# Top-k sparse and linear attention with gated operator selection and output projection

A Trainium2 kernel in raw Bass, and a series of changes to it. Each change is traced through the code, then its result is given.

The kernel runs a software pipeline over batches, with `it` from -2 to B + 1 and eight units per iteration, and spreads it over the sync, Pool, vector, scalar and tensor queues. For each unit the tensor engine forms scores in `score_ps`, the vector engine finds the largest entries, the scalar engine writes exponentials into `e`, and the Pool and scalar engines share the `below` tiles that mark entries under the twelfth largest. `turn` transposes `e` with the marked entries pushed far below zero, the scalar engine's Relu stores the result in `kept`, and `product` multiplies it with `v_aug` into the single bank `pv_ps`. That bank is reused in turn for attention output, row sums, `osT` and the final projection. Order between the queues comes from counting semaphores, most of whose thresholds are computed from the iteration and unit.

## The inputs

The reference program's inputs, by name, type and shape:

~~~text
L0_attn_x: float32 [32, 256, 128]
L0_attn_Wqkv: float32 [384, 128]
L0_attn_bqkv: float32 [384]
L0_attn_q_gamma: float32 [8]
L0_attn_q_beta: float32 [8]
L0_attn_k_gamma: float32 [8]
L0_attn_k_beta: float32 [8]
L0_attn_alpha: float32 [16]
L0_attn_Wproj: float32 [128, 128]
L0_attn_bproj: float32 [128]
L0_ffn_W: float32 [8, 128, 128]
L0_ffn_b: float32 [8, 128]
L0_ffn_logits: float32 [8]
L0_ffn_u: float32 [8]
~~~

## The kernel

This version passes the check below. Parts that the changes do not touch are left out, as marked.

~~~python
from contextlib import ExitStack
import numpy as np
import concourse.bass as bass
from concourse import mybir
F32 = mybir.dt.float32
BF16 = mybir.dt.bfloat16
ALU = mybir.AluOpType
ACT = mybir.ActivationFunctionType
AX_X = mybir.AxisListType.X
P = 128
H = 16
D = 8
C = H * D
N = 256
NT = N // P
TOPK = max(1, int(N * 0.05))
LN_EPS = 1e-5
SUM_EPS = 1e-8
SHARE_MIN = 1e-20
Z_EPS = 1e-6
SIDE_SCALE = float(np.float32(D) ** -0.25)
UNITS = H // 2
TILES = 4
QUADS = H // 4
VW = 32
VA = D + 1
REMOVED = -1.0
HUGE = float(2 ** 40)
PARTS = 3
SLOTS = [(0, 0), (0, 1), (0, 2), (1, 0), (1, 1), (1, 2), (2, 0), (2, 1)]
SLOTS_OF = ((slice(0, 3), slice(3, 6), slice(6, 8)), (slice(0, 8, 3), slice(1, 8, 3), slice(2, 8, 3)))
ROWS = len(SLOTS) * D
POOL_TILES = (3, 2, 3, 3, 4, 3, 2, 2)
POOL_SUM = sum(POOL_TILES)
POOL_UPTO = tuple(sum(POOL_TILES[:v]) for v in range(UNITS + 1))
RING = 8
FIRST = 4
XRING = 4
STEPS = 5
GROUPS = 2 * NT * H
def wait(engine, semaphore, value):
    if isinstance(value, int) and value <= 0:
        return None
    return engine.wait_ge(semaphore, value)
def wait_alone(engine, semaphore, value, passed):
    w = wait(engine, semaphore, value)
    if w is not None:
        w.then_inc(passed, 1)
def build(nc, x, Wqkv, bqkv, q_gamma, q_beta, k_gamma, k_beta, alpha, Wproj, bproj, W, bW, logits, u, y):
    B = x.shape[0]
    OPS = W.shape[0]
# ... lines 52 to 55 left out
    scratch = nc.dram_tensor("part_slots", (2, H * ROWS, N), BF16, kind="Internal").ap()
    x_t = x.rearrange("b (t p) c -> b p t c", p=P)
    y_t = y.rearrange("b (t p) c -> b p t c", p=P)
    def exists(batch):
        return not isinstance(batch, int) or 0 <= batch < B
    with ExitStack() as ctx:
        def sb(name, shape, dt=F32):
            return ctx.enter_context(nc.sbuf_tensor(name, shape, dt))
        def ps(name, shape, dt=F32):
            return ctx.enter_context(nc.psum_tensor(name, shape, dt))
        def sem(name):
            return ctx.enter_context(nc.semaphore(name))
# ... lines 68 to 124 left out
        qfT = sb("qfT", [P, N])
        over = sb("over", [P, 3 * NT * H, VA])
        over_log = sb("over_log", [P, 3 * NT * H])
        over_rec = sb("over_rec", [P, 3 * NT * H])
        sums_sb, lin_raw = over[:, 0:NT * H], over[:, NT * H:2 * NT * H]
        k_sum = over[:, 2 * NT * H:, D]
        sums_rec, lin_rec, k_rec = (over_rec[:, i * NT * H:(i + 1) * NT * H] for i in range(3))
        lin = sb("lin", [P, 2, NT, C])
        x_res = sb("x_res", [P, NT, C])
        top = sb("top", [P, 2, TILES, 9])
        drop = sb("drop", [P, 2, TILES, 9])
        e8 = sb("e8", [P, 2, TILES, 8])
        next8 = sb("next8", [P, RING, TILES, 8])
        rest = sb("rest", [P, TILES, N])
        e = sb("e", [P, RING, TILES, N])
        below = sb("below", [P, RING, TILES, N], BF16)
        kept = sb("kept", [P, 4, 2, NT, N])
        z = sb("z", [P, 2, NT, H])
        oT = sb("oT", [P, 2, QUADS // 2, 2, N])
        o_sparse = sb("o_sparse", [P, NT, C])
        osT = sb("osT", [P, N])
        out_sb = sb("out_sb", [P, NT, C])
        score_ps = ps("score_ps", [P, 2, 2, NT, N])
        turn_ps = ps("turn_ps", [P, 2, NT, N])
        pv_ps = ps("pv_ps", [P, 512])
        work_ps = ps("work_ps", [P, 512])
        names = """wqk_loaded wvp_loaded bq_loaded gb_loaded gate_loaded ops_loaded even_x_loaded odd_x_loaded res_loaded y_stored
            pool_const pool_step gather_ready ident_ready setup_p setup_q gate_step
            wqk_copied w_vpT wvp_copied wqk_ready bqk_ready gb_ready gate_diff gate_logs mix_ready wv_ready bv_ready head_ready bout_ready
            scores_ready top_ready rest_ready next_ready drop_ready e8_ready waits_passed
            exp_done below_pool below_act turn_ready turn_copied pv_ready pv_copied
            x_stats x_mean rsqrt_step rsqrt_ready newton xn_ready
            w_xT xT_copied w_qk_ready sq_ready sq_step raw_ready ss_ready
            n_step qkn_ready w_qkT w_rest part_ready slots_written first_loaded slots_loaded
            dmax_ready dsub_ready dexp_ready ksum_step ksum_ready over_logs over_ready feat_ready
            w_v_ready v_copied w_kv kv_ready w_qfT qfT_copied w_lin lin_copied lin_ready
            w_turn sums_copied eps_ready osp_ready w_osT osT_copied w_out y_ready""".split()
        s = {n: sem(n) for n in names}
        x_loaded = (s["even_x_loaded"], s["odd_x_loaded"])
        block = ctx.enter_context(nc.Block())
        def iterations(engine, body):
            for it in range(-2, B + 2):
                body(it, it % 2, it % XRING)
        @block.sync
        def _(sp):
            sp.dma_start(x_sb[:, 0], x_t[0]).then_inc(x_loaded[0], 16)
# ... lines 171 to 183 left out
            def store(it):
                if exists(it - 2):
                    wait_alone(sp, s["y_ready"], it - 1, s["waits_passed"])
                    sp.dma_start(y_t[it - 2], out_sb[:]).then_inc(s["y_stored"], 16)
            def body(it, par, xr):
                nxt = 1 - par
                if exists(it + 3) and not (isinstance(it, int) and it < -1):
                    wait_alone(sp, s["xn_ready"], NT * (it + 2), s["waits_passed"])
                    sp.dma_start(x_sb[:, nxt], x_t[it + 3]).then_inc(x_loaded[nxt], 16)
                if exists(it - 2):
                    wait_alone(sp, s["y_ready"], it - 2, s["waits_passed"])
                    sp.dma_start(x_res[:], x_t[it - 2]).then_inc(s["res_loaded"], 16)
                if exists(it + 1):
                    wait_alone(sp, s["first_loaded"], 32 * (it + 1), s["waits_passed"])
                    wait_alone(sp, s["slots_loaded"], 32 * (it + 1), s["waits_passed"])
                    for p in range(PARTS):
                        wait_alone(sp, s["part_ready"], PARTS * (it + 1) + p + 1, s["waits_passed"])
                        for side in range(2):
                            slots = SLOTS_OF[side][p]
                            n = len(range(len(SLOTS))[slots])
                            dst = scratch[side].rearrange("(c s) n -> c s n", c=C)[:, slots]
                            sp.dma_start(dst, part[:, p, side, :].unsqueeze(1).to_broadcast([P, n, N])).then_inc(
                                s["slots_written"], 16)
                    wait_alone(sp, s["slots_written"], 16 * 2 * PARTS * (it + 2), s["waits_passed"])
                    wait_alone(sp, s["scores_ready"], UNITS * it, s["waits_passed"])
                    for units, loaded in ((slice(0, FIRST), "first_loaded"), (slice(FIRST, UNITS), "slots_loaded")):
                        for side, dst in enumerate((q_slots, k_slots)):
                            sp.dma_start(dst[:, nxt, units],
                                         scratch[side].rearrange("(g p) n -> p g n", p=P)[:, units]).then_inc(
                                             s[loaded], 16)
                store(it)
# ... lines 215 to 217 left out
        def _(pool):
            def select(out, op, fill, base_, pattern, mult, n):
                pool.wait_ge(s["pool_step"], n)
                return nc.gpsimd.affine_select(out=out, in_=out, compare_op=op, fill=fill, base=base_,
                                               pattern=pattern, channel_multiplier=mult)
# ... lines 223 to 226 left out
            nc.gpsimd.memset(ones_row[:], 1.0).then_inc(s["pool_const"], 1)
            nc.gpsimd.memset(ones3[:], 1.0).then_inc(s["gather_ready"], 1)
            nc.gpsimd.memset(v_aug[:], 0.0).then_inc(s["pool_step"], 1)
            select(minus_huge[:], ALU.not_equal, -HUGE, 0, [[-1, P]], 1, 4).then_inc(s["pool_const"], 1)
            select(own_head[:], ALU.is_ge, 0.0, 0, [[-D, H], [0, VA]], 1, 4).then_inc(s["pool_step"], 1)
            select(own_head[:], ALU.is_ge, 0.0, D - 1, [[D, H], [0, VA]], -1, 5).then_inc(s["pool_const"], 1)
            for par in range(2):
                nc.gpsimd.memset(v_aug[:, par, :, :, D:VA], 1.0).then_inc(s["pool_const"], 1)
            nc.gpsimd.memset(top[:], 0.0).then_inc(s["pool_const"], 1)
            nc.gpsimd.memset(eps_row[:], 0.0).then_inc(s["pool_step"], 1)
# ... lines 237 to 240 left out
            used = gather[:].rearrange("p (j e) -> p j e", e=VA)
            select(used, ALU.not_equal, 1.0, 0, [[-VW, 4], [-1, VA]], 1, 7).then_inc(s["gather_ready"], 1)
            select(minus_one[:], ALU.not_equal, -1.0, 0, [[-1, P]], 1, 8).then_inc(s["gather_ready"], 1)
            pool.wait_ge(s["pool_const"], 7)
            gb = gamma[:].rearrange("p a h d -> p (a h d)")
            bb = beta[:].rearrange("p a h d -> p (a h d)")
            def halves(ap):
                return ap.rearrange("p (t f) -> p t f", t=NT)
            def heads(ap):
                return ap.rearrange("p (g d) -> p g d", d=D)
            def spread(ap):
                return ap.unsqueeze(2).to_broadcast([P, NT * 2 * H, D])
            def refine(it):
                lo = 0 if exists(it + 1) else GROUPS
                hi = GROUPS + NT if exists(it + 2) else GROUPS
                n = STEPS * (it + 2)
                v, r, half, out = (rsqrt[:, i, lo:hi] for i in range(4))
                pool.wait_ge(s["rsqrt_ready"], 2 * (it + 3))
                nc.gpsimd.tensor_tensor(half, half, v, ALU.mult).then_inc(s["newton"], 1)
                wait_alone(pool, s["newton"], n + 1, s["waits_passed"])
                nc.gpsimd.tensor_scalar(half, half, -1.0, 1.5, ALU.mult, ALU.add).then_inc(s["newton"], 1)
                pool.wait_ge(s["newton"], n + 2)
                nc.gpsimd.tensor_tensor(out, r, half, ALU.mult).then_inc(s["newton"], 1)
            def shift(it):
                n = STEPS * (it + 2)
                pool.wait_ge(s["newton"], n + 3)
                nc.gpsimd.tensor_tensor(x_shift[:, 0], moments[:, GROUPS:, 0], rsqrt[:, 3, GROUPS:],
                                        ALU.mult).then_inc(s["newton"], 1)
                wait_alone(pool, s["newton"], n + 4, s["waits_passed"])
                nc.gpsimd.tensor_scalar(x_shift[:, 1], x_shift[:, 0], -1.0, None, ALU.mult).then_inc(s["newton"], 1)
            def normalise(it, n):
                if n == 0:
                    pool.wait_ge(s["raw_ready"], it + 2)
                    pool.wait_ge(s["newton"], STEPS * (it + 2) + 3)
                    nc.gpsimd.tensor_tensor(heads(qk_a[:]), heads(qk_raw[:]), spread(rsqrt[:, 3, 0:GROUPS]),
                                            ALU.mult).then_inc(s["n_step"], 1)
                else:
                    pool.wait_ge(s["n_step"], 2 * (it + 1) + n)
                    dst, src, other, op, done = (
                        (qk_b, qk_a, gb, ALU.mult, "n_step"), (qkn, qk_b, bb, ALU.add, "qkn_ready"))[n - 1]
                    nc.gpsimd.tensor_tensor(halves(dst[:]), halves(src[:]),
                                            other.unsqueeze(1).to_broadcast([P, NT, 2 * C]),
                                            op).then_inc(s[done], 1)
            step = [0]
            def setup(ins):
                step[0] += 1
                ins.then_inc(s["setup_q"], 1)
                pool.wait_ge(s["setup_q"], step[0])
            def stage_shares():
                pool.wait_ge(s["gb_loaded"], 16 * 4)
                for i in range(2):
                    for dst, src in ((gamma, gamma_in), (beta, beta_in)):
                        nc.gpsimd.tensor_scalar(dst[:, i], src[:, i].unsqueeze(1).to_broadcast([P, H, D]), SIDE_SCALE, None,
                                                ALU.mult).then_inc(s["gb_ready"], 1)
                wait_alone(pool, s["mix_ready"], 1, s["waits_passed"])
                cols = slice(2 * C, 3 * C)
                row = b_row[:, cols]
# ... lines 298 to 310 left out
                setup(nc.gpsimd.tensor_tensor(total, total, r1, ALU.add))
                nc.gpsimd.tensor_tensor(bias3[:, cols], total, r2, ALU.add).then_inc(s["bv_ready"], 1)
                pool.wait_ge(s["wvp_copied"], 1)
                v4 = w_v[:].rearrange("p (h d) -> p h d", d=D)
                nc.gpsimd.tensor_tensor(v4, v4, mix[:, 3, :].unsqueeze(2).to_broadcast([P, H, D]),
                                        ALU.mult).then_inc(s["wv_ready"], 1)
                nc.gpsimd.tensor_scalar(eps_ident[:], ident[:], SUM_EPS, None, ALU.mult).then_inc(s["eps_ready"], 1)
            def body(it, par, xr):
                nxt = 1 - par
                for u_ in range(UNITS):
# ... lines 321 to 323 left out
                    if exists(it):
                        q = u_ % 2
                        wait(pool, s["e8_ready"], g - 1)
                        wait_alone(pool, s["top_ready"], TILES * (g + 1), s["waits_passed"])
                        nc.gpsimd.tensor_tensor(drop[:, q], top[:, q], top[:, q, :, 1:2].to_broadcast(
                            [P, TILES, 9]), ALU.subtract).then_inc(s["drop_ready"], 1)
                    if u_ == 0 and it >= 0 and exists(it + 1):
                        pool.wait_ge(s["sq_ready"], it + 2)
                        src = qk_sq[:].rearrange("p (g d) -> p g d", d=D)
                        for i, (dst, w) in enumerate(((sq_half[:], 4), (sq_quarter[:], 2),
                                                      (moments[:, 0:GROUPS, 1:2], 1))):
                            if i:
                                pool.wait_ge(s["sq_step"], 2 * it + i)
                            nc.gpsimd.tensor_tensor(dst, src[:, :, 0:w], src[:, :, w:2 * w], ALU.add).then_inc(
                                s["sq_step" if i < 2 else "ss_ready"], 1)
                            src = dst
                    if u_ == 4 and it >= -1 and exists(it + 2):
                        shift(it)
                    if u_ == 2 and it >= 0 and exists(it + 1):
                        normalise(it, 1)
                    if u_ == 3 and it >= 0 and exists(it + 1):
                        normalise(it, 2)
                    if exists(it if u_ >= 2 else it - 1):
                        r = (u_ - 2) % RING
                        for t in range(POOL_TILES[r]):
                            wait_alone(pool, s["next_ready"], TILES * (g - 2) + t + 1, s["waits_passed"])
                            nc.gpsimd.tensor_scalar(below[:, r, t, :], e[:, r, t, :],
                                                    next8[:, r, t, TOPK - 9:TOPK - 8], None,
                                                    ALU.is_lt).then_inc(s["below_pool"], 1)
                    if u_ == 1 and it >= 0 and (exists(it + 1) or exists(it + 2)):
                        refine(it)
                    if u_ == 1 and it >= 0 and exists(it + 1):
                        normalise(it, 0)
                    if u_ == 3 and it >= 0 and exists(it + 1):
                        pool.wait_ge(s["dmax_ready"], it + 2)
                        nc.gpsimd.tensor_tensor(heads(d_sub[:]), heads(qkn[:]), spread(d_max[:]),
                                                ALU.subtract).then_inc(s["dsub_ready"], 1)
                    if u_ == 0 and exists(it - 1):
                        pool.wait_ge(s["over_ready"], it + 1)
                        nc.gpsimd.tensor_tensor(lin[:, nxt].rearrange("p t (h d) -> p (t h) d", d=D),
                                                lin_raw[:, :, 0:D],
                                                lin_rec.unsqueeze(2).to_broadcast([P, NT * H, D]),
                                                ALU.mult).then_inc(s["lin_ready"], 1)
                    if u_ == 4 and it >= -1 and exists(it + 2):
                        pool.wait_ge(s["newton"], STEPS * (it + 3))
                        wait(pool, s["w_xT"], it + 3)
                        for t in range(NT):
                            nc.gpsimd.tensor_scalar(xn[:, t], x_sb[:, par, t], rsqrt[:, 3, GROUPS + t:GROUPS + t + 1],
                                                    x_shift[:, 1, t:t + 1], ALU.mult, ALU.add).then_inc(s["xn_ready"], 1)
                    if u_ == 5 and exists(it + 1):
                        pool.wait_ge(s["dexp_ready"], it + 2)
                        src = qk_exp[:, nxt, :, 1, :].rearrange("p t (h d) -> p t h d", d=D)
                        for i, (dst, w) in enumerate(((k_half[:], 4), (k_quarter[:], 2),
# ... lines 377 to 379 left out
                            dst = dst.rearrange("p (t h) w -> p t h w", t=NT)
                            nc.gpsimd.tensor_tensor(dst, src[:, :, :, 0:w], src[:, :, :, w:2 * w], ALU.add).then_inc(
                                s["ksum_step" if i < 2 else "ksum_ready"], 1)
                            src = dst
# ... lines 384 to 398 left out
        def _(dve):
            step = [0]
            def setup(ins):
                step[0] += 1
                ins.then_inc(s["setup_p"], 1)
                dve.wait_ge(s["setup_p"], step[0])
# ... lines 405 to 417 left out
            def newton(cols, n):
                v, r, half, out = (rsqrt[:, i, cols] for i in range(4))
                dve.wait_ge(s["rsqrt_ready"], 2 * (n // STEPS + 1))
                nc.vector.tensor_tensor(half, half, v, ALU.mult).then_inc(s["newton"], 1)
                alone(s["newton"], n + 1)
                nc.vector.tensor_scalar(half, half, -1.0, 1.5, ALU.mult, ALU.add).then_inc(s["newton"], 1)
                dve.wait_ge(s["newton"], n + 2)
                nc.vector.tensor_tensor(out, r, half, ALU.mult).then_inc(s["newton"], 1)
            def stage_weights():
                dve.wait_ge(s["bq_loaded"], 16)
# ... lines 428 to 453 left out
                setup(nc.vector.reciprocal(mix[:, 2, :], mix[:, 1, :]))
                nc.vector.tensor_scalar(mix[:, 3, :], mix[:, 2, :], SHARE_MIN, None, ALU.max).then_inc(s["mix_ready"], 1)
                alone(s["mix_ready"], 1)
                setup(nc.vector.tensor_scalar(mix[:, 4, :], mix[:, 2, :], -1.0, 1.0, ALU.mult, ALU.add))
                setup(nc.vector.reciprocal(mix[:, 5, :], mix[:, 3, :]))
                setup(nc.vector.tensor_tensor(mix[:, 6, :], mix[:, 4, :], mix[:, 5, :], ALU.mult))
            def stage_squares():
                dve.wait_ge(s["sq_ready"], 1)
                nc.vector.tensor_reduce(moments[:, 0:GROUPS, 1], qk_sq[:].rearrange("p (g d) -> p g d", d=D), AX_X, ALU.add).then_inc(
                    s["ss_ready"], 1)
            def stage_normalise():
                newton(slice(0, GROUPS + NT), STEPS)
                def heads(ap):
                    return ap.rearrange("p (g d) -> p g d", d=D)
                def halves(ap):
                    return ap.rearrange("p (t f) -> p t f", t=NT)
                def spread(ap):
                    return ap.unsqueeze(2).to_broadcast([P, NT * 2 * H, D])
# ... lines 472 to 479 left out
                nc.vector.tensor_tensor(halves(qkn[:]), halves(qk_b[:]), beta[:].rearrange(
                    "p a h d -> p (a h d)").unsqueeze(1).to_broadcast([P, NT, 2 * C]), ALU.add).then_inc(
                        s["qkn_ready"], 1)
                dve.wait_ge(s["qkn_ready"], 1)
                nc.vector.tensor_reduce(d_max[:], heads(qkn[:]), AX_X, ALU.max).then_inc(s["dmax_ready"], 1)
                dve.wait_ge(s["dmax_ready"], 1)
                nc.vector.tensor_tensor(heads(d_sub[:]), heads(qkn[:]), spread(d_max[:]), ALU.subtract).then_inc(
# ... lines 487 to 499 left out
            def stage_select():
                dve.wait_ge(s["ops_loaded"], 16 * 3)
                for dst, src, n in ((w_sel, w_ops, P), (b_sel, b_ops, PARTS)):
                    setup(nc.vector.tensor_tensor(src[:], src[:], gate[0:n, 8, :].unsqueeze(2).to_broadcast([n, OPS, C]),
                                                  ALU.mult))
                    setup(nc.vector.tensor_tensor(src[:, 0:4], src[:, 0:4], src[:, 4:8], ALU.add))
                    setup(nc.vector.tensor_tensor(src[:, 0:2], src[:, 0:2], src[:, 2:4], ALU.add))
                    setup(nc.vector.tensor_tensor(dst[:], src[:, 0], src[:, 1], ALU.add))
            def stage_out_bias():
                setup(nc.vector.tensor_tensor(b_out[:], b_out[:], b_sel[:], ALU.add))
                in_parts(b_out[:], slice(3 * C, 4 * C)).then_inc(s["bout_ready"], 1)
            def alone(semaphore, value):
                wait_alone(dve, semaphore, value, s["waits_passed"])
            def body(it, par, xr):
                nxt = 1 - par
                def largest(g, q, t):
                    alone(s["scores_ready"], g + 1)
                    nc.vector.max(top[:, q, t, 1:9], score_ps[:, q, t // 2, t % 2, :]).then_inc(s["top_ready"], 1)
                def remove(u_, t):
                    g1 = it * UNITS + u_ - 1
                    wait(dve, s["next_ready"], TILES * (g1 - 1) + t + 1)
                    alone(s["e8_ready"], g1 + 1)
                    nc.vector.match_replace(rest[:, t, :], e8[:, (u_ - 1) % 2, t, :], e[:, (u_ - 1) % RING, t, :],
                                            REMOVED).then_inc(s["rest_ready"], 1)
                def following(u_, t):
                    alone(s["rest_ready"], TILES * (it * UNITS + u_ - 1) + t + 1)
                    nc.vector.max(next8[:, (u_ - 1) % RING, t, :], rest[:, t, :]).then_inc(s["next_ready"], 1)
# ... lines 527 to 588 left out
        def _(act):
# ... lines 590 to 595 left out
            def stage_gate():
                act.wait_ge(s["gate_diff"], 1)
                act.wait_ge(s["gate_loaded"], 16 * 3)
                nc.scalar.activation(gate[:, 9, :], gate[:, 3, :], ACT.Exp,
                                     accum_out=gate[:, 5, 0:1]).then_inc(s["gate_step"], 1)
                nc.scalar.activation(gate[:, 10, :], gate[:, 1, :], ACT.Ln).then_inc(s["gate_step"], 1)
                nc.scalar.activation(mix[:, 1, :], mix[:, 0, :], ACT.Exp, scale=-1.0).then_inc(s["gate_logs"], 1)
                act.wait_ge(s["gate_step"], 2)
                nc.scalar.activation(gate[:, 5, 1:2], gate[:, 5, 0:1], ACT.Ln)
                nc.scalar.activation(gate[:, 6, :], gate[:, 10, :], ACT.Ln, scale=-1.0).then_inc(s["gate_logs"], 1)
# ... lines 606 to 624 left out
            def over_range(it):
                first = 0 if exists(it - 1) else 1 if exists(it) else 2
                last = 3 if exists(it + 1) else 2 if exists(it) else 1
                return first * NT * H, last * NT * H
            def body(it, par, xr):
                nxt = 1 - par
                for u_ in range(UNITS):
# ... lines 632 to 634 left out
                    if exists(it if u_ >= 4 else it - 1):
                        wait(act, s["pv_ready"], it * QUADS + (u_ - 8) // 2 + 1)
                        act.wait_ge(s["turn_ready"], g - 3)
                        nc.scalar.activation(kept[:, u_ % 4], turn_ps[:], ACT.Relu).then_inc(s["turn_copied"], 1)
                    if u_ == 7 and it >= -1 and (exists(it + 1) or exists(it) or exists(it - 1)):
                        wait(act, s["lin_ready"], it)
# ... lines 641 to 644 left out
                    if u_ == 1 and exists(it - 2):
                        act.wait_ge(s["w_osT"], it - 1)
                        nc.scalar.copy(osT[:], pv_ps[:, 0:N]).then_inc(s["osT_copied"], 1)
                    if u_ == 1 and (exists(it + 1) or exists(it + 2)):
                        rsqrt_steps(it)
# ... lines 650 to 664 left out
                    if exists(it):
                        act.wait_ge(s["drop_ready"], g + 1)
                        if u_ == 0:
                            wait(act, s["w_turn"], it - 1)
                        wait(act, s["turn_ready"], g - RING + 1)
                        for t in range(TILES):
                            nc.scalar.activation(e[:, u_ % RING, t, :], score_ps[:, u_ % 2, t // 2, t % 2, :], ACT.Exp,
                                                 bias=drop[:, u_ % 2, t, 0:1],
                                                 accum_out=z[:, par, t % 2, 2 * u_ + t // 2:2 * u_ + t // 2 + 1]
                                                 ).then_inc(s["exp_done"], 1)
                        nc.scalar.activation(e8[:, u_ % 2], drop[:, u_ % 2, :, 1:9], ACT.Exp).then_inc(s["e8_ready"], 1)
                    if exists(it if u_ >= 2 else it - 1):
                        r = (u_ - 2) % RING
                        act.wait_ge(s["next_ready"], TILES * (g - 1))
                        for t in range(POOL_TILES[r], TILES):
                            nc.scalar.activation(below[:, r, t, :], e[:, r, t, :], ACT.Relu, scale=-1.0,
                                                 bias=next8[:, r, t, TOPK - 9:TOPK - 8]).then_inc(s["below_act"], 1)
                    if u_ in (0, 4) and exists(it - 1):
                        act.wait_ge(s["pv_ready"], it * QUADS + (u_ - 6) // 2 + 1)
                        if u_ == 0:
                            wait(act, s["w_turn"], it - 2)
                        nc.scalar.copy(oT[:, nxt, u_ // 4].rearrange("p a n -> p (a n)"), pv_ps[:]).then_inc(
                            s["pv_copied"], 1)
                    if u_ == 5 and exists(it - 1):
                        act.wait_ge(s["w_turn"], it)
                        wait(act, s["osp_ready"], it - 1)
                        nc.scalar.copy(sums_sb.rearrange("p g e -> p (g e)"), pv_ps[:, 0:NT * H * VA]).then_inc(
                            s["sums_copied"], 1)
                    if u_ == 0 and exists(it):
# ... lines 694 to 705 left out
                    if u_ == 3 and exists(it - 2):
                        act.wait_ge(s["w_out"], it - 1)
                        wait(act, s["y_stored"], 16 * (it - 2))
                        nc.scalar.copy(out_sb[:], pv_ps[:, 0:NT * C].rearrange("p (t c) -> p t c", t=NT)).then_inc(
                            s["y_ready"], 1)
                    if u_ == 5 and it == -2:
# ... lines 712 to 735 left out
                    if (it, u_) == (-2, 7):
                        act.wait_ge(s["w_vpT"], 1)
                        nc.scalar.copy(w_v[:], pv_ps[:, 0:C])
                        nc.scalar.copy(w_proj[:], pv_ps[:, C:2 * C]).then_inc(s["wvp_copied"], 1)
            iterations(act, body)
        @block.tensor
        def _(pe):
# ... lines 743 to 748 left out
            def body(it, par, xr):
                nxt = 1 - par
                def scores(u_):
# ... lines 752 to 755 left out
                    if v_ == FIRST:
                        pe.wait_ge(s["slots_loaded"], 32 * (it + 1))
                    wait_alone(pe, s["exp_done"], TILES * (g1 - 1), s["waits_passed"])
                    for t in range(TILES):
                        hh, nt = t // 2, t % 2
# ... lines 761 to 764 left out
                def turn(u_):
                    g2 = it * UNITS + u_ - 4
                    r = (u_ - 4) % RING
                    batch = it if u_ >= 4 else it - 1
                    pe.wait_ge(s["below_pool"], POOL_SUM * batch + POOL_UPTO[r + 1])
                    wait(pe, s["below_act"], (UNITS * TILES - POOL_SUM) * batch + TILES * (r + 1) - POOL_UPTO[r + 1])
                    wait(pe, s["turn_copied"], g2)
                    for hh in range(2):
                        for nt in range(NT):
                            t = 2 * hh + nt
                            for mc in range(NT):
                                dst = turn_ps[:, hh, mc, nt * P:(nt + 1) * P]
                                keys = slice(mc * P, (mc + 1) * P)
                                mm(dst, e[:, r, t, keys], ident[:], start=True, stop=False, is_transpose=True)
                                last = mm(dst, below[:, r, t, keys], minus_huge[:], start=False, stop=True)
                    last.then_inc(s["turn_ready"], 1)
                def product(u_):
                    quad = it * QUADS + (u_ - 6) // 2
                    side = par if u_ >= 6 else nxt
                    q = (u_ - 6) // 2 % 4
                    half = 1 - q % 2
                    pe.wait_ge(s["turn_copied"], 2 * (quad + 1))
                    wait(pe, s["pv_copied"], quad // 2)
                    if u_ == 6:
                        wait(pe, s["sums_copied"], it)
                    if u_ == 2 and exists(it - 2):
                        pe.wait_ge(s["osT_copied"], it - 1)
                    if u_ == 4 and exists(it - 2):
                        pe.wait_ge(s["y_ready"], it - 1)
                    for mc in range(NT):
                        for j in range(4):
                            v_ = 2 * q + j // 2
                            last = mm(pv_ps[32 * j:32 * (j + 1), half * N:(half + 1) * N], v_aug[:, side, mc, 4 * q + j, :],
                                      kept[:, v_ % 4, j % 2, mc, :], start=(mc == 0), stop=(mc == NT - 1),
                                      tile_position=(0, 32 * j))
                    last.then_inc(s["pv_ready"], 1)
                def sums():
                    pe.wait_ge(s["pv_copied"], QUADS // 2 * it)
                    for t in range(NT):
                        for q in range(QUADS):
                            at = (t * QUADS + q) * 4 * VA
                            mm(pv_ps[:, at:at + 4 * VA], oT[:, nxt, q // 2, 1 - q % 2, t * P:(t + 1) * P], gather[:],
                               start=(t == 0 and q == 0), stop=False, skip_group_check=True)
                    if it == 1:
                        pe.wait_ge(s["eps_ready"], 1)
                    for t in range(NT):
                        over_t = pv_ps[:, t * H * VA:(t + 1) * H * VA].rearrange("p (h e) -> p h e", e=VA)[:, :, D]
                        last = mm(over_t, eps_ident[:], z[:, nxt, t, :], start=False, stop=True, skip_group_check=True)
                    last.then_inc(s["w_turn"], 1)
                def remainder(p):
                    pe.wait_ge(s["part_ready"], PARTS * (it + 1) + p + 1)
                    mm(work_ps[:], minus_one[:], part[:, p].rearrange("p a n -> p (a n)"), start=False,
                       stop=True, skip_group_check=True).then_inc(s["w_rest"], 1)
                def early(u_):
# ... lines 819 to 823 left out
                            pe.wait_ge(s["v_copied"], it + 1)
                        for t in range(NT):
                            last = nc.tensor.transpose(work_ps[:, t * P:(t + 1) * P], qk_exp[:, par, t, 0, :], ident[:])
                        last.then_inc(s["w_qfT"], 1)
                    if u_ == 1 and exists(it - 2):
                        pe.wait_ge(s["osp_ready"], it - 1)
                        pe.wait_ge(s["lin_ready"], it - 1)
                        pe.wait_ge(s["pv_copied"], QUADS // 2 * it - 1 if exists(it - 1) else QUADS // 2 * B)
                        for t in range(NT):
                            dst = pv_ps[:, t * P:(t + 1) * P]
                            mm(dst, o_sparse[:, t, :], ident[:], start=True, stop=False, is_transpose=True)
                            last = mm(dst, lin[:, par, t, :], ident[:], start=False, stop=True, is_transpose=True)
                        last.then_inc(s["w_osT"], 1)
                    if u_ == 3 and exists(it - 2):
                        pe.wait_ge(s["osT_copied"], it - 1)
                        pe.wait_ge(s["bout_ready"], 1)
                        pe.wait_ge(s["res_loaded"], 16 * (it - 1))
                        for t in range(NT):
                            dst = pv_ps[:, t * C:(t + 1) * C]
                            mm(dst, ident[:], x_res[:, t, :], start=True, stop=False)
                            mm(dst, xnT[:, (xr - 2) % XRING, t * P:(t + 1) * P], w_sel[:], start=False, stop=False)
                            mm(dst, ones3[:], bias3[:, 3 * C:4 * C], start=False, stop=False)
                            last = mm(dst, osT[:, t * P:(t + 1) * P], w_proj[:], start=False, stop=True)
                        last.then_inc(s["w_out"], 1)
                    if u_ == 5 and exists(it + 1):
                        remainder(1)
                    if u_ == 6 and exists(it + 1):
                        if it == -1:
                            pe.wait_ge(s["wv_ready"], 1)
                            pe.wait_ge(s["bv_ready"], 1)
                        pe.wait_ge(s["part_ready"], PARTS * (it + 2))
                        for t in range(NT):
                            dst = work_ps[:, t * C:(t + 1) * C]
                            mm(dst, xnT[:, (xr + 1) % XRING, t * P:(t + 1) * P], w_v[:], start=True, stop=False)
                            last = mm(dst, ones3[:], bias3[:, 2 * C:3 * C], start=False, stop=True)
                        last.then_inc(s["w_v_ready"], 1)
                    if u_ == 7 and exists(it + 2):
                        pe.wait_ge(s["xT_copied"], it + 4)
                        if it == -2:
                            pe.wait_ge(s["wqk_ready"], 1)
                            pe.wait_ge(s["pool_const"], 7)
                            pe.wait_ge(s["gather_ready"], 3)
                        for t in range(NT):
                            dst = work_ps[:, t * 2 * C:(t + 1) * 2 * C]
                            mm(dst, xnT[:, (xr + 2) % XRING, t * P:(t + 1) * P], w_qk[:], start=True, stop=False)
                            if it == -2 and t == 0:
                                pe.wait_ge(s["bqk_ready"], 1)
                            last = mm(dst, ones3[:], bias3[:, 0:2 * C], start=False, stop=True)
                        last.then_inc(s["w_qk_ready"], 1)
                def late(u_):
                    if u_ == 1 and exists(it):
                        pe.wait_ge(s["qfT_copied"], it + 1)
                        pe.wait_ge(s["feat_ready"], it + 1)
                        for t in range(NT):
                            mm(work_ps[:, 0:H * VA], k_feat[:, t, :], v_aug[:, par, t, :, 0:VA],
                               start=(t == 0), stop=False)
                        last = mm(work_ps[:, 0:H * VA], ones_row[:], eps_row[:].rearrange("o h e -> o (h e)"),
# ... lines 881 to 907 left out
                def other_weights():
                    pe.wait_ge(s["wvp_loaded"], 16 * 2)
                    for i in range(2):
                        last = nc.tensor.transpose(pv_ps[:, i * P:(i + 1) * P], w_in[:, 2 + i, :], ident[:])
                    last.then_inc(s["w_vpT"], 1)
# ... lines 913 to 926 left out
_NAMES = ["L0_attn_x", "L0_attn_Wqkv", "L0_attn_bqkv", "L0_attn_q_gamma", "L0_attn_q_beta", "L0_attn_k_gamma",
          "L0_attn_k_beta", "L0_attn_alpha", "L0_attn_Wproj", "L0_attn_bproj", "L0_ffn_W", "L0_ffn_b",
          "L0_ffn_logits", "L0_ffn_u"]
def kernel(**inputs):
# ... lines 931 to 934 left out
    for name in _NAMES:
        a = np.ascontiguousarray(inputs[name])
        arrays[f"in_{name}"] = a
        args.append(nc.dram_tensor(f"in_{name}", a.shape, mybir.dt.from_np(a.dtype), kind="ExternalInput").ap())
    shape = arrays["in_L0_attn_x"].shape
    args.append(nc.dram_tensor("out_y", shape, F32, kind="ExternalOutput").ap())
# ... lines 941 to 944 left out
~~~

## The check

Each version is built for the chip and then run in the instruction-level simulator with its race detector on. The run must end, and the outputs must be finite and agree with the reference within bounds. A version can fail by a data race (a PSUM bank conflict among them), a semaphore race, a deadlock, NaN or inf, wrong values, a read of memory that it has not written, or a refusal by the build. The simulator fills memory that was never written with NaN and refuses most reads of bytes that still belong to an earlier tile.

## Change 1, to the kernel above

~~~diff
--- before.py
+++ after.py
@@ -30,7 +30,7 @@
 SLOTS = [(0, 0), (0, 1), (0, 2), (1, 0), (1, 1), (1, 2), (2, 0), (2, 1)]
 SLOTS_OF = ((slice(0, 3), slice(3, 6), slice(6, 8)), (slice(0, 8, 3), slice(1, 8, 3), slice(2, 8, 3)))
 ROWS = len(SLOTS) * D
-POOL_TILES = (3, 2, 3, 3, 4, 3, 2, 2)
+POOL_TILES = (3, 2, 4, 3, 4, 3, 3, 2)
 POOL_SUM = sum(POOL_TILES)
 POOL_UPTO = tuple(sum(POOL_TILES[:v]) for v in range(UNITS + 1))
 RING = 8
@@ -337,8 +337,6 @@
                             nc.gpsimd.tensor_tensor(dst, src[:, :, 0:w], src[:, :, w:2 * w], ALU.add).then_inc(
                                 s["sq_step" if i < 2 else "ss_ready"], 1)
                             src = dst
-                    if u_ == 4 and it >= -1 and exists(it + 2):
-                        shift(it)
                     if u_ == 2 and it >= 0 and exists(it + 1):
                         normalise(it, 1)
                     if u_ == 3 and it >= 0 and exists(it + 1):
@@ -358,6 +356,8 @@
                         pool.wait_ge(s["dmax_ready"], it + 2)
                         nc.gpsimd.tensor_tensor(heads(d_sub[:]), heads(qkn[:]), spread(d_max[:]),
                                                 ALU.subtract).then_inc(s["dsub_ready"], 1)
+                    if u_ == 4 and it >= -1 and exists(it + 2):
+                        shift(it)
                     if u_ == 0 and exists(it - 1):
                         pool.wait_ge(s["over_ready"], it + 1)
                         nc.gpsimd.tensor_tensor(lin[:, nxt].rearrange("p t (h d) -> p (t h) d", d=D),
~~~

The change gives the Pool engine four `below` tiles instead of three in the third slot and three instead of two in the seventh, and moves the Pool's `shift(it)` behind the unit's `below` and `d_sub` work. Two things are to be checked: whether `turn`'s thresholds on `below_pool` and `below_act` cover every tile it reads, and whether `shift` still takes its place in the `newton` count before `xn` reads `x_shift`.

The Pool loop `for t in range(POOL_TILES[r])` adds one to `below_pool` per tile, and the scalar engine's `for t in range(POOL_TILES[r], TILES)` adds one to `below_act`. With the new tuple `POOL_SUM` is 24 and `POOL_UPTO` runs 0, 3, 5, 9, 12, 16, 19, 22, 24. For slot 2 `turn` waits for 24 * batch + 9 and 8 * batch + 12 - 9 = 3; Pool has written 3 + 2 + 4 = 9 tiles and the scalar engine 1 + 2 + 0 = 3. For slot 6 the thresholds are 22 and 28 - 22 = 6, again both running totals. A batch closes at 24 and 8, so every tile is covered.

`shift(it)` runs only at `u_ == 4`, where the one piece of work it crosses is the `below` loop on `below`, `e` and `next8`. With n = `STEPS * (it + 2)` it waits for n + 3 and raises `newton` to n + 4 and n + 5. The `xn` step still stands later under the same guard and waits for `STEPS * (it + 3)`, which is n + 5. It therefore reads a finished `x_shift[:, 1]`.

Verdict: it passes the check.

Result: the version passed the check.

## Change 2, to the kernel above

~~~diff
--- before.py
+++ after.py
@@ -30,7 +30,7 @@
 SLOTS = [(0, 0), (0, 1), (0, 2), (1, 0), (1, 1), (1, 2), (2, 0), (2, 1)]
 SLOTS_OF = ((slice(0, 3), slice(3, 6), slice(6, 8)), (slice(0, 8, 3), slice(1, 8, 3), slice(2, 8, 3)))
 ROWS = len(SLOTS) * D
-POOL_TILES = (3, 2, 3, 3, 4, 3, 2, 2)
+POOL_TILES = (3, 3, 3, 3, 3, 3, 3, 3)
 POOL_SUM = sum(POOL_TILES)
 POOL_UPTO = tuple(sum(POOL_TILES[:v]) for v in range(UNITS + 1))
 RING = 8
@@ -137,6 +137,7 @@
         next8 = sb("next8", [P, RING, TILES, 8])
         rest = sb("rest", [P, TILES, N])
         e = sb("e", [P, RING, TILES, N])
+        gap = sb("gap", [P, 2, TILES, N], BF16)
         below = sb("below", [P, RING, TILES, N], BF16)
         kept = sb("kept", [P, 4, 2, NT, N])
         z = sb("z", [P, 2, NT, H])
@@ -152,7 +153,7 @@
             pool_const pool_step gather_ready ident_ready setup_p setup_q gate_step
             wqk_copied w_vpT wvp_copied wqk_ready bqk_ready gb_ready gate_diff gate_logs mix_ready wv_ready bv_ready head_ready bout_ready
             scores_ready top_ready rest_ready next_ready drop_ready e8_ready waits_passed
-            exp_done below_pool below_act turn_ready turn_copied pv_ready pv_copied
+            exp_done gap_step below_pool below_act turn_ready turn_copied pv_ready pv_copied
             x_stats x_mean rsqrt_step rsqrt_ready newton xn_ready
             w_xT xT_copied w_qk_ready sq_ready sq_step raw_ready ss_ready
             n_step qkn_ready w_qkT w_rest part_ready slots_written first_loaded slots_loaded
@@ -337,19 +338,21 @@
                             nc.gpsimd.tensor_tensor(dst, src[:, :, 0:w], src[:, :, w:2 * w], ALU.add).then_inc(
                                 s["sq_step" if i < 2 else "ss_ready"], 1)
                             src = dst
-                    if u_ == 4 and it >= -1 and exists(it + 2):
-                        shift(it)
                     if u_ == 2 and it >= 0 and exists(it + 1):
                         normalise(it, 1)
                     if u_ == 3 and it >= 0 and exists(it + 1):
                         normalise(it, 2)
                     if exists(it if u_ >= 2 else it - 1):
                         r = (u_ - 2) % RING
-                        for t in range(POOL_TILES[r]):
-                            wait_alone(pool, s["next_ready"], TILES * (g - 2) + t + 1, s["waits_passed"])
-                            nc.gpsimd.tensor_scalar(below[:, r, t, :], e[:, r, t, :],
-                                                    next8[:, r, t, TOPK - 9:TOPK - 8], None,
-                                                    ALU.is_lt).then_inc(s["below_pool"], 1)
+                        half, many = u_ % 2, POOL_TILES[r]
+                        for t in range(many):
+                            pool.wait_ge(s["next_ready"], TILES * (g - 2) + t + 1)
+                            nc.gpsimd.tensor_scalar(gap[:, half, t, :], e[:, r, t, :], -1.0,
+                                                    next8[:, r, t, TOPK - 9:TOPK - 8], ALU.mult,
+                                                    ALU.add).then_inc(s["gap_step"], 1)
+                        pool.wait_ge(s["gap_step"], POOL_SUM * ((g - 2) // UNITS) + POOL_UPTO[r + 1])
+                        nc.gpsimd.tensor_scalar(below[:, r, 0:many], gap[:, half, 0:many], HUGE, 0.0, ALU.min,
+                                                ALU.max).then_inc(s["below_pool"], many)
                     if u_ == 1 and it >= 0 and (exists(it + 1) or exists(it + 2)):
                         refine(it)
                     if u_ == 1 and it >= 0 and exists(it + 1):
@@ -358,6 +361,8 @@
                         pool.wait_ge(s["dmax_ready"], it + 2)
                         nc.gpsimd.tensor_tensor(heads(d_sub[:]), heads(qkn[:]), spread(d_max[:]),
                                                 ALU.subtract).then_inc(s["dsub_ready"], 1)
+                    if u_ == 4 and it >= -1 and exists(it + 2):
+                        shift(it)
                     if u_ == 0 and exists(it - 1):
                         pool.wait_ge(s["over_ready"], it + 1)
                         nc.gpsimd.tensor_tensor(lin[:, nxt].rearrange("p t (h d) -> p (t h) d", d=D),
@@ -787,8 +792,6 @@
                     wait(pe, s["pv_copied"], quad // 2)
                     if u_ == 6:
                         wait(pe, s["sums_copied"], it)
-                    if u_ == 2 and exists(it - 2):
-                        pe.wait_ge(s["osT_copied"], it - 1)
                     if u_ == 4 and exists(it - 2):
                         pe.wait_ge(s["y_ready"], it - 1)
                     for mc in range(NT):
~~~

The change has the Pool engine compute `below` through a new `gap` buffer, sets `POOL_TILES` to three throughout, moves `shift`, and drops `product`'s `osT_copied` wait at `u_ == 2`. Two things are to be checked: whether the `gap_step` and `below_pool` counts match the tiles written when their waiters pass, and whether `product` at `u_ == 2` writes `pv_ps` only when `osT`'s copy cannot be disturbed.

Each unit adds three to `gap_step`, and the clamp waits for `POOL_SUM * ((g - 2) // UNITS) + POOL_UPTO[r + 1]`, which is 24 per earlier batch plus 3 * (r + 1): the running total through its own third tile. The clamp then adds `many` = 3 to `below_pool`, the number `turn` expects for each slot. These counts hold.

At it = 2 the scalar engine's `u_ == 1` step copies `pv_ps[:, 0:N]` into `osT`. `product(2)` has quad = 8 - 2 = 6 and waits for `turn_copied` at 14 and `pv_copied` at 3. The third `pv_copied` comes from the scalar engine's `u_ == 0`. The fourteenth `turn_copied` comes from the `kept` activation at `u_ == 1`, which stands before the `osT` copy. Both waits can pass while that copy still reads.

Here `half` is 1, so the matmuls write columns 256:512. Yet 512 fp32 columns are one 2 KiB bank, and the Trainium skill's PSUM page forbids two engines in one bank and quadrant together, whatever the bytes. The first matmul races with the copy.

Verdict: it fails with a data race.

Result: the version failed with a data race.

~~~text
PsumBankConflict: PSUM bank conflict (core 0): PE WRITE(pv_ps) and the earlier Activation READ(pv_ps) both use PSUM bank 6, partitions 0-31, and nothing orders them: the earlier instruction is Activation instruction #184 and engine PE is only synchronized with Activation instructions through #183. Two engines may not access one 2048-byte PSUM bank within the same 32-partition quadrant at the same time, reads included and whether or not their bytes overlap (here partitions 0-127 on Activation and 0-31 on PE): the bank is one single-ported RAM per partition and the hardware does not arbitrate. On trn2 the NEFF runs to completion and NRT reports TRAINIUM_NC_ERROR_TYPE_PSUM_COLLISION (NRT_EXEC_COMPLETED_WITH_ERR, code 1004), a colliding read can return corrupted data and a colliding Activation or DVE write is mostly dropped; measured for every pairing of a PE write, an Activation read or write and a DVE read or write in one block, clean across quadrants and across banks. Order the two with a semaphore wait, or put them on different banks. (neuron-cc's scheduler fences such pairs, in a pass concourse does not run; Tile serializes the accesses to each PSUM bank.)
[cut]
~~~

## Change 3, to the kernel above

~~~diff
--- before.py
+++ after.py
@@ -836,6 +836,7 @@
                         last.then_inc(s["w_osT"], 1)
                     if u_ == 3 and exists(it - 2):
                         pe.wait_ge(s["osT_copied"], it - 1)
+                        pe.wait_ge(s["pv_copied"], QUADS * it - 1 if exists(it - 1) else QUADS * B)
                         pe.wait_ge(s["bout_ready"], 1)
                         pe.wait_ge(s["res_loaded"], 16 * (it - 1))
                         for t in range(NT):
@@ -862,7 +863,7 @@
                         if it == -2:
                             pe.wait_ge(s["wqk_ready"], 1)
                             pe.wait_ge(s["pool_const"], 7)
-                            pe.wait_ge(s["gather_ready"], 3)
+                            pe.wait_ge(s["gather_ready"], 4)
                         for t in range(NT):
                             dst = work_ps[:, t * 2 * C:(t + 1) * 2 * C]
                             mm(dst, xnT[:, (xr + 2) % XRING, t * P:(t + 1) * P], w_qk[:], start=True, stop=False)
~~~

The change adds a `pv_copied` wait before the output matmuls at `u_ == 3` and raises the tensor engine's first `gather_ready` wait from 3 to 4. Two things are to be checked: whether `pv_copied` can reach `QUADS * it - 1`, or `QUADS * B`, from copies that do not themselves depend on this point, and whether the Pool engine's setup increments `gather_ready` at least four times.

`pv_copied` gains one from the scalar engine's copy at `u_ in (0, 4)`, two per batch. The new wait first runs at it = 2 and asks for `QUADS * it - 1` = 7. Iteration 1 gives counts 1 and 2, and `u_ == 0` of iteration 2 gives 3. The next copy, at `u_ == 4`, waits for `pv_ready` at 8, which `product(4)` raises behind this very wait. Seven cannot come, and `QUADS * B` is twice the 2 * B copies of a run. This is a deadlock of its own, but it lies four iterations in.

The tensor engine meets the other line at it = -2, `u_ == 7`. The Pool setup adds to `gather_ready` with `nc.gpsimd.memset(ones3[:], 1.0)`, with the `select` on `used` and with the `select` on `minus_one`. That straight-line code runs once, so the count ends at 3 and a wait for 4 stays closed. The matmuls behind it never raise `w_qk_ready`, no batch gets queries or keys, and the tensor queue stops there. `y_ready` never comes, so `store` never writes an output: a deadlock.

Verdict: it deadlocks.

Result: the version deadlocked.

~~~text
DeadlockException: Deadlock detected!
simulate(): machine quiescent with 42 timeline(s) still parked — deadlock:
  core 0 I-12274: parked on SemWait { wait: SyncWait { sync_type: semaphore, id: 152, ant_name: Some("w_qk_ready"), wait_mode: sem_ge_imm, wait_value: Some(1), wait_reg: None }, receive_overhead_ns: 8 }
  core 0 I-12275: parked on DeviceAcquire { device: Engine { engine: Activation, component: WAIT_STAGE }, role: OTHER, parts: DeviceParts { mask: 65535, mode: 0 } }
  core 0 I-12277: parked on DeviceAcquire { device: Engine { engine: Activation, component: WAIT_STAGE }, role: OTHER, parts: DeviceParts { mask: 65535, mode: 0 } }
  core 0 I-12278: parked on DeviceAcquire { device: Engine { engine: Activation, component: WAIT_STAGE }, role: OTHER, parts: DeviceParts { mask: 65535, mode: 0 } }
[cut]
~~~

## Change 4, to the kernel above

~~~diff
--- before.py
+++ after.py
@@ -794,12 +794,12 @@
                     for mc in range(NT):
                         for j in range(4):
                             v_ = 2 * q + j // 2
-                            last = mm(pv_ps[32 * j:32 * (j + 1), half * N:(half + 1) * N], v_aug[:, side, mc, 4 * q + j, :],
+                            last = mm(pv_ps[32 * j:32 * (j + 1), 0:N], v_aug[:, side, mc, 4 * q + j, :],
                                       kept[:, v_ % 4, j % 2, mc, :], start=(mc == 0), stop=(mc == NT - 1),
                                       tile_position=(0, 32 * j))
                     last.then_inc(s["pv_ready"], 1)
                 def sums():
-                    pe.wait_ge(s["pv_copied"], QUADS // 2 * it)
+                    pe.wait_ge(s["pv_copied"], QUADS * it)
                     for t in range(NT):
                         for q in range(QUADS):
                             at = (t * QUADS + q) * 4 * VA
~~~

The change makes every `product` write columns `0:N` of `pv_ps` instead of alternating halves, and makes `sums` wait for `QUADS * it` on `pv_copied`. Two things are to be checked: whether both quads of a pair are present in `pv_ps` when the scalar engine copies it whole into `oT`, and whether `pv_copied` reaches `QUADS * it` without needing work that follows `sums`.

The scalar engine's copy into `oT` reads all of `pv_ps[:]`, 512 columns, at `u_ in (0, 4)`. At it = 1, `u_ == 0`, it waits for `pv_ready` at 4 - 3 + 1 = 2: quad 0 from `product(6)` of iteration 0 and quad 1 from `product(0)` of iteration 1. With `half * N:(half + 1) * N`, quad 0 filled columns 256:512 and quad 1 columns 0:256. Now both write `0:N`. Quad 1, with `start=(mc == 0)`, overwrites quad 0, and neither reaches columns 256:512. The setup's `other_weights` transposes also stop at 2 * P = 256. The copy therefore reads columns of `pv_ps` that its quads never wrote.

The `sums` wait holds a second fault. At it = 1 it asks for 4, while iteration 1 supplies copies 1 and 2. The third belongs to `u_ == 0` of iteration 2, behind the scalar engine's `act.wait_ge(s["w_turn"], it)` at `u_ == 5`, and `w_turn` is raised by `sums` itself. That circle would close later: the copy that makes `pv_copied` 1 already performs the unwritten read.

Verdict: it reads memory that it has not written, or goes out of bounds.

Result: the version read memory that it had not written, or went out of bounds.

~~~text
RuntimeError: Attempt to read data for psum tensor pv_ps (id: 3) accessed memory that's partially uninitialized
~~~

## Change 5, on top of change 1

~~~diff
--- before.py
+++ after.py
@@ -787,8 +787,6 @@
                     wait(pe, s["pv_copied"], quad // 2)
                     if u_ == 6:
                         wait(pe, s["sums_copied"], it)
-                    if u_ == 2 and exists(it - 2):
-                        pe.wait_ge(s["osT_copied"], it - 1)
                     if u_ == 4 and exists(it - 2):
                         pe.wait_ge(s["y_ready"], it - 1)
                     for mc in range(NT):
~~~

The change removes the wait on `osT_copied` that `product` made at `u_ == 2` before its matmuls into `pv_ps`. Two things are to be checked: whether the waits that remain keep these matmuls clear of the scalar engine's copy of `pv_ps` into `osT` in every iteration, the last ones included, and whether the `osT_copied` wait at `u_ == 3` still precedes every later use of `osT` and its columns.

`pv_ps` is 512 fp32 columns, 2 KiB, so one PSUM bank. At `u_ == 1` the scalar engine reads `pv_ps[:, 0:N]` into `osT`. In iteration it, `product(2)` has quad = 4 * it - 2, and its remaining waits are `turn_copied` at 8 * it - 2 and `pv_copied` at 2 * it - 1; at it = 2 these are 14 and 3. The scalar engine reaches the first with its `kept` activation at `u_ == 1`, which stands above the `osT` copy, and the second with the `oT` copy at `u_ == 0`. Neither count covers the `osT` copy, in the first such iteration or the last.

`half` is 1, so the matmuls write columns 256:512, starting with partitions 0 to 31. The copy reads columns 0:256 on all 128 partitions. The columns differ, but bank and quadrant are the same, and hardware does not arbitrate two engines there.

The `osT_copied` wait at `u_ == 3` still precedes the matmuls that read `osT` and reuse its columns. It stands after `product(2)`, whose first matmul already races with the copy.

Verdict: it fails with a data race.

Result: the version failed with a data race.

~~~text
PsumBankConflict: PSUM bank conflict (core 0): PE WRITE(pv_ps) and the earlier Activation READ(pv_ps) both use PSUM bank 6, partitions 0-31, and nothing orders them: the earlier instruction is Activation instruction #183 and engine PE is only synchronized with Activation instructions through #182. Two engines may not access one 2048-byte PSUM bank within the same 32-partition quadrant at the same time, reads included and whether or not their bytes overlap (here partitions 0-127 on Activation and 0-31 on PE): the bank is one single-ported RAM per partition and the hardware does not arbitrate. On trn2 the NEFF runs to completion and NRT reports TRAINIUM_NC_ERROR_TYPE_PSUM_COLLISION (NRT_EXEC_COMPLETED_WITH_ERR, code 1004), a colliding read can return corrupted data and a colliding Activation or DVE write is mostly dropped; measured for every pairing of a PE write, an Activation read or write and a DVE read or write in one block, clean across quadrants and across banks. Order the two with a semaphore wait, or put them on different banks. (neuron-cc's scheduler fences such pairs, in a pass concourse does not run; Tile serializes the accesses to each PSUM bank.)
[cut]
~~~

## Change 6, on top of change 1

~~~diff
--- before.py
+++ after.py
@@ -30,7 +30,7 @@
 SLOTS = [(0, 0), (0, 1), (0, 2), (1, 0), (1, 1), (1, 2), (2, 0), (2, 1)]
 SLOTS_OF = ((slice(0, 3), slice(3, 6), slice(6, 8)), (slice(0, 8, 3), slice(1, 8, 3), slice(2, 8, 3)))
 ROWS = len(SLOTS) * D
-POOL_TILES = (3, 2, 4, 3, 4, 3, 3, 2)
+POOL_TILES = (3, 3, 3, 3, 3, 3, 3, 3)
 POOL_SUM = sum(POOL_TILES)
 POOL_UPTO = tuple(sum(POOL_TILES[:v]) for v in range(UNITS + 1))
 RING = 8
@@ -137,6 +137,7 @@
         next8 = sb("next8", [P, RING, TILES, 8])
         rest = sb("rest", [P, TILES, N])
         e = sb("e", [P, RING, TILES, N])
+        gap = sb("gap", [P, 2, TILES, N], BF16)
         below = sb("below", [P, RING, TILES, N], BF16)
         kept = sb("kept", [P, 4, 2, NT, N])
         z = sb("z", [P, 2, NT, H])
@@ -152,7 +153,7 @@
             pool_const pool_step gather_ready ident_ready setup_p setup_q gate_step
             wqk_copied w_vpT wvp_copied wqk_ready bqk_ready gb_ready gate_diff gate_logs mix_ready wv_ready bv_ready head_ready bout_ready
             scores_ready top_ready rest_ready next_ready drop_ready e8_ready waits_passed
-            exp_done below_pool below_act turn_ready turn_copied pv_ready pv_copied
+            exp_done gap_step below_pool below_act turn_ready turn_copied pv_ready pv_copied
             x_stats x_mean rsqrt_step rsqrt_ready newton xn_ready
             w_xT xT_copied w_qk_ready sq_ready sq_step raw_ready ss_ready
             n_step qkn_ready w_qkT w_rest part_ready slots_written first_loaded slots_loaded
@@ -343,11 +344,15 @@
                         normalise(it, 2)
                     if exists(it if u_ >= 2 else it - 1):
                         r = (u_ - 2) % RING
-                        for t in range(POOL_TILES[r]):
-                            wait_alone(pool, s["next_ready"], TILES * (g - 2) + t + 1, s["waits_passed"])
-                            nc.gpsimd.tensor_scalar(below[:, r, t, :], e[:, r, t, :],
-                                                    next8[:, r, t, TOPK - 9:TOPK - 8], None,
-                                                    ALU.is_lt).then_inc(s["below_pool"], 1)
+                        half, many = u_ % 2, POOL_TILES[r]
+                        for t in range(many):
+                            pool.wait_ge(s["next_ready"], TILES * (g - 2) + t + 1)
+                            nc.gpsimd.tensor_scalar(gap[:, half, t, :], e[:, r, t, :], -1.0,
+                                                    next8[:, r, t, TOPK - 9:TOPK - 8], ALU.mult,
+                                                    ALU.add).then_inc(s["gap_step"], 1)
+                        pool.wait_ge(s["gap_step"], POOL_SUM * ((g - 2) // UNITS) + POOL_UPTO[r + 1])
+                        nc.gpsimd.tensor_scalar(below[:, r, 0:many], gap[:, half, 0:many], HUGE, 0.0, ALU.min,
+                                                ALU.max).then_inc(s["below_pool"], many)
                     if u_ == 1 and it >= 0 and (exists(it + 1) or exists(it + 2)):
                         refine(it)
                     if u_ == 1 and it >= 0 and exists(it + 1):
~~~

The change sets `POOL_TILES` to three throughout and has the Pool engine form each `below` tile in two steps, a difference in the new buffer `gap` and one clamp over all tiles. Two things are to be checked: whether the `gap_step` threshold covers exactly the `gap` tiles that the clamp reads, and whether each half of `gap` is overwritten only after the clamp that reads it.

Each unit handled by the Pool engine adds three to `gap_step`, one per tile of `gap[:, half]`. The clamp waits for `POOL_SUM * ((g - 2) // UNITS) + POOL_UPTO[r + 1]`. With three throughout that is 24 * batch + 3 * (r + 1), for slot 2 of batch 1, 33. Eight units of batch 0 give 24 and three of batch 1 give 9, so the wait opens exactly when the third tile of this unit is complete. The clamp reads `0:many`, the same three tiles, and its increment of 3 matches `turn`. What it writes is the positive part of `next8` minus `e`, as the scalar engine's Relu with `scale=-1.0` does for its tile.

`half` is `u_ % 2`, so consecutive units alternate, across `u_` 7 to 0 as well, and a half is rewritten two units later. In between, the following unit has waited for its own `gap_step` total, counted on instructions queued behind the first clamp. By the Trainium skill's GPSIMD page each core finishes its share of one instruction before starting the next, and an instruction completes only when all eight cores have. That wait therefore proves the clamp finished before its half is written again.

Verdict: it passes the check.

Result: the version passed the check.

## Change 7, on top of change 6

~~~diff
--- before.py
+++ after.py
@@ -30,7 +30,7 @@
 SLOTS = [(0, 0), (0, 1), (0, 2), (1, 0), (1, 1), (1, 2), (2, 0), (2, 1)]
 SLOTS_OF = ((slice(0, 3), slice(3, 6), slice(6, 8)), (slice(0, 8, 3), slice(1, 8, 3), slice(2, 8, 3)))
 ROWS = len(SLOTS) * D
-POOL_TILES = (3, 3, 3, 3, 3, 3, 3, 3)
+POOL_TILES = (3, 3, 3, 3, 4, 3, 3, 3)
 POOL_SUM = sum(POOL_TILES)
 POOL_UPTO = tuple(sum(POOL_TILES[:v]) for v in range(UNITS + 1))
 RING = 8
@@ -338,6 +338,8 @@
                             nc.gpsimd.tensor_tensor(dst, src[:, :, 0:w], src[:, :, w:2 * w], ALU.add).then_inc(
                                 s["sq_step" if i < 2 else "ss_ready"], 1)
                             src = dst
+                    if u_ == 4 and it >= -1 and exists(it + 2):
+                        shift(it)
                     if u_ == 2 and it >= 0 and exists(it + 1):
                         normalise(it, 1)
                     if u_ == 3 and it >= 0 and exists(it + 1):
@@ -361,8 +363,6 @@
                         pool.wait_ge(s["dmax_ready"], it + 2)
                         nc.gpsimd.tensor_tensor(heads(d_sub[:]), heads(qkn[:]), spread(d_max[:]),
                                                 ALU.subtract).then_inc(s["dsub_ready"], 1)
-                    if u_ == 4 and it >= -1 and exists(it + 2):
-                        shift(it)
                     if u_ == 0 and exists(it - 1):
                         pool.wait_ge(s["over_ready"], it + 1)
                         nc.gpsimd.tensor_tensor(lin[:, nxt].rearrange("p t (h d) -> p (t h) d", d=D),
~~~

The change gives the Pool engine a fourth tile in the fifth slot of `POOL_TILES` and moves `shift(it)` back ahead of `normalise` and the `gap` work. Two things are to be checked: whether the `gap_step`, `below_pool` and `below_act` thresholds agree with slots of unequal size, and whether `shift` at its earlier place finds `newton` and `moments` ready and leaves `x_shift` safe for its readers.

The tuple now sums to 25, and `POOL_UPTO` runs 0, 3, 6, 9, 12, 16, 19, 22, 25. In slot 4 the loop writes four tiles of `gap[:, half]`, which has `TILES` = 4, and the clamp waits for 25 * batch + 16, the running total, then adds `many` = 4. The scalar engine's range is empty there. `turn` for slot 4 waits for 25 * batch + 16 and 7 * batch + 20 - 16 = 4; the scalar engine has written 1 + 1 + 1 + 1 + 0 = 4. The batch closes at 25 and 7, so all three thresholds agree.

At `u_ == 4` the only work that `shift` newly precedes is the `gap` work, and its `pool.wait_ge(s["newton"], n + 3)` moves with it. At it = 0, n is 10: `refine` at `u_ == 1` waits for `rsqrt_ready` and raises 11 to 13, `shift` waits for 13 before it reads `moments`, raises 14 and 15, and `xn` waits for 15. The instructions of `refine` are queued behind the previous `xn` step, and each Pool core works in order, so 13 also proves that the old `x_shift` has been read.

Verdict: it passes the check.

Result: the version passed the check.

## Change 8, on top of change 6

~~~diff
--- before.py
+++ after.py
@@ -338,6 +338,8 @@
                             nc.gpsimd.tensor_tensor(dst, src[:, :, 0:w], src[:, :, w:2 * w], ALU.add).then_inc(
                                 s["sq_step" if i < 2 else "ss_ready"], 1)
                             src = dst
+                    if u_ == 4 and it >= -1 and exists(it + 2):
+                        shift(it)
                     if u_ == 2 and it >= 0 and exists(it + 1):
                         normalise(it, 1)
                     if u_ == 3 and it >= 0 and exists(it + 1):
~~~

The change adds a call of `shift(it)` at `u_ == 4` ahead of the `normalise` calls and keeps the call that already stands after the `d_sub` step. Two things are to be checked: whether `newton` rises by the `STEPS` per iteration that its waiters assume, and whether every write of `x_shift` is ordered against the instructions that read it.

With n = `STEPS * (it + 2)`, three instructions bring `newton` to n + 3 and one `shift` to n + 5 = `STEPS * (it + 3)`, where `xn` and the next iteration begin. Two calls bring n + 7, at it = -1 twelve instead of ten. In iteration 0 `refine`'s waits for 11 and 12 would pass at once. The count is a fault, but it acts only after the second call's first write.

At it = -1 no `gap` work separates the calls, since `exists(it if u_ >= 2 else it - 1)` is false. The first call writes `x_shift[:, 0]`, raising 9, waits for 9, and issues the `tensor_scalar` that reads `x_shift[:, 0]` and raises 10 when complete. The second call waits for n + 3 = 8, long reached, and writes `x_shift[:, 0]` again. Neither 8 nor 9 says that the read has ended, so this write races with it.

By the Trainium skill's GPSIMD page each core finishes its share of the read before the write, so this overlap breaks only the check's rule.

Verdict: it fails with a data race.

Result: the version failed with a data race.

~~~text
RaceCondition: Single-core race (core 0)
WRITE(x_shift) without proper synchronization with prior op READ(x_shift) which is Pool instruction #42, but this WRITE is only synchronized with Pool instructions through #41.
Prior Instruction I-861 :  PL TensorScalarPtr out=[dt.float32@x_shift_set+2:[[4, 128], [1, 2]]] in=[dt.float32@x_shift_set:[[4, 128], [1, 2]], -1] op0=AluOpType.mult reverse0=False op1=AluOpType.bypass reverse1=False apply_transpose=False is_tensor_scalar_addr=False is_scalar_tensor_tensor=False is_tensor_tensor_scan=False negate_second_output=False  update:S[newton]++1
Current Instruction I-863 :  PL TensorTensor wait:S[newton]>=8 out=[dt.float32@x_shift_set:[[4, 128], [1, 2]]] in=[dt.float32@moments_set+128:[[132, 128], [2, 2]], dt.float32@rsqrt_set+262:[[264, 128], [1, 2]]] op=AluOpType.mult  update:S[newton]++1
~~~
